# Read-out point of the prefill products in the third step of a GRU kernel with a background Strassen-Winograd input projection

A Trainium2 kernel in Tile, reviewed for correctness before it was run.

## The reference

~~~python
import numpy as np
import jax
import jax.numpy as jnp
def _softmax(x, axis=-1):
    return jax.nn.softmax(x, axis=axis)
def _gelu(x):
    return jax.nn.gelu(x, approximate=True)
def _silu(x):
    return jax.nn.silu(x)
def _sigmoid(x):
    return jax.nn.sigmoid(x)
def _layernorm(x, axis=-1, eps=1e-05):
    m = jnp.mean(x, axis=axis, keepdims=True)
    v = jnp.var(x, axis=axis, keepdims=True)
    return (x - m) / jnp.sqrt(v + eps)
def _scatter_add(tgt, idx, src, axis=0):
    return tgt.at[idx].add(src)
def _segment_sum(src, seg, n):
    return jax.ops.segment_sum(src, seg, n)
kernel_name = 'mk_cond_resid_d1_seqx_r2_fb1bed'
def setup_inputs(seed: int=0):
    np.random.seed(seed)
    _w = jnp.asarray
    def _rec_inputs():
        import jax
        import jax.numpy as jnp
        _rk = jax.random.key(seed)
        x = -0.000125 + 0.9999 * jax.random.normal(jax.random.fold_in(_rk, 1), (64, 128, 512), jnp.float32)
        _lenS = 128 - jax.random.randint(jax.random.fold_in(_rk, 7), (64,), 0, max(1, 128 // 4) + 1, jnp.int32)
        _lenS2 = 128 - jax.random.randint(jax.random.fold_in(_rk, 8), (64,), 0, max(1, 128 // 4) + 1, jnp.int32)
        cond_1024 = -0.00493535 + 1.00056 * jax.random.normal(jax.random.fold_in(_rk, 11), (64, 512), jnp.float32)
        return (x, cond_1024)
    x, cond_1024 = _rec_inputs()
    def _L0_cond_setup():
        import jax, jax.numpy as jnp
        import numpy as np
        INPUT_DIM = 512
        HIDDEN_DIM = 512
        CHUNK_SIZE = 4
        def _linear_params(key, fan_in, fan_out):
            kw, kb = jax.random.split(key)
            bound = 1.0 / np.sqrt(fan_in)
            W = jax.random.uniform(kw, (fan_in, fan_out), jnp.float32, -bound, bound)
            b = jax.random.uniform(kb, (fan_out,), jnp.float32, -bound, bound)
            return (W, b)
        def _gru_forward(x, h0, Wz, bz, Wr, br, Wh, bh, Wp, bp):
            B, T, D = x.shape
            t = jnp.arange(T)
            do_prop = ((t + 1) % CHUNK_SIZE == 0) & (t < T - 1)
            xs = jnp.transpose(x, (1, 0, 2))
            def step(h, inp):
                x_t, prop = inp
                comb = jnp.concatenate([x_t, h], axis=-1)
                z = jax.nn.sigmoid(comb @ Wz + bz)
                r = jax.nn.sigmoid(comb @ Wr + br)
                comb2 = jnp.concatenate([x_t, r * h], axis=-1)
                h_cand = jnp.tanh(comb2 @ Wh + bh)
                h_new = (1.0 - z) * h + z * h_cand
                h_next = jnp.where(prop, jnp.tanh(h_new @ Wp + bp), h_new)
                return (h_next, h_new)
            _, ys = jax.lax.scan(step, h0, (xs, do_prop))
            return jnp.transpose(ys, (1, 0, 2))
        key = jax.random.key(seed)
        ks = jax.random.split(key, 6)
        x = jax.random.normal(ks[0], (64, 256, INPUT_DIM), jnp.float32)
        h0 = jax.random.normal(ks[1], (64, HIDDEN_DIM), jnp.float32)
        Wz, bz = _linear_params(ks[2], INPUT_DIM + HIDDEN_DIM, HIDDEN_DIM)
        Wr, br = _linear_params(ks[3], INPUT_DIM + HIDDEN_DIM, HIDDEN_DIM)
        Wh, bh = _linear_params(ks[4], INPUT_DIM + HIDDEN_DIM, HIDDEN_DIM)
        Wp, bp = _linear_params(ks[5], HIDDEN_DIM, HIDDEN_DIM)
        return {'x': x, 'h0': h0, 'Wz': Wz, 'bz': bz, 'Wr': Wr, 'br': br, 'Wh': Wh, 'bh': bh, 'Wp': Wp, 'bp': bp}
    _L0_cond_all = _L0_cond_setup()
    _L0_cond_in = {k: v for k, v in _L0_cond_all.items() if k in ('Wz', 'bz', 'Wr', 'br', 'Wh', 'bh', 'Wp', 'bp')}
    del _L0_cond_all
    return {'x': x, 'cond_1024': cond_1024, 'L0_cond_Wz': _L0_cond_in['Wz'], 'L0_cond_bz': _L0_cond_in['bz'], 'L0_cond_Wr': _L0_cond_in['Wr'], 'L0_cond_br': _L0_cond_in['br'], 'L0_cond_Wh': _L0_cond_in['Wh'], 'L0_cond_bh': _L0_cond_in['bh'], 'L0_cond_Wp': _L0_cond_in['Wp'], 'L0_cond_bp': _L0_cond_in['bp']}
def reference(x, cond_1024, L0_cond_Wz, L0_cond_bz, L0_cond_Wr, L0_cond_br, L0_cond_Wh, L0_cond_bh, L0_cond_Wp, L0_cond_bp):
    import jax
    import jax.numpy as jnp
    def _L0_cond_ref(x, h0, Wz, bz, Wr, br, Wh, bh, Wp, bp):
        import jax, jax.numpy as jnp
        import numpy as np
        INPUT_DIM = 512
        HIDDEN_DIM = 512
        CHUNK_SIZE = 4
        def _linear_params(key, fan_in, fan_out):
            kw, kb = jax.random.split(key)
            bound = 1.0 / np.sqrt(fan_in)
            W = jax.random.uniform(kw, (fan_in, fan_out), jnp.float32, -bound, bound)
            b = jax.random.uniform(kb, (fan_out,), jnp.float32, -bound, bound)
            return (W, b)
        def _gru_forward(x, h0, Wz, bz, Wr, br, Wh, bh, Wp, bp):
            B, T, D = x.shape
            t = jnp.arange(T)
            do_prop = ((t + 1) % CHUNK_SIZE == 0) & (t < T - 1)
            xs = jnp.transpose(x, (1, 0, 2))
            def step(h, inp):
                x_t, prop = inp
                comb = jnp.concatenate([x_t, h], axis=-1)
                z = jax.nn.sigmoid(comb @ Wz + bz)
                r = jax.nn.sigmoid(comb @ Wr + br)
                comb2 = jnp.concatenate([x_t, r * h], axis=-1)
                h_cand = jnp.tanh(comb2 @ Wh + bh)
                h_new = (1.0 - z) * h + z * h_cand
                h_next = jnp.where(prop, jnp.tanh(h_new @ Wp + bp), h_new)
                return (h_next, h_new)
            _, ys = jax.lax.scan(step, h0, (xs, do_prop))
            return jnp.transpose(ys, (1, 0, 2))
        return _gru_forward(x, h0, Wz, bz, Wr, br, Wh, bh, Wp, bp)
    x = x + _L0_cond_ref(x, cond_1024, L0_cond_Wz, L0_cond_bz, L0_cond_Wr, L0_cond_br, L0_cond_Wh, L0_cond_bh, L0_cond_Wp, L0_cond_bp)
    return x
_drawn_inputs = setup_inputs
def setup_inputs(seed=0):
    import zlib
    import numpy as np
    out = dict(_drawn_inputs(seed))
    spreads = {}
    factors = {'L0_cond_bz': 28.431,
     'L0_cond_Wr': 23.515,
     'L0_cond_br': 64.0,
     'L0_cond_bh': 4.394,
     'L0_cond_bp': 7.723}
    for name, (base, spread) in spreads.items():
        noise = np.random.default_rng([zlib.crc32(name.encode()), seed]).standard_normal(out[name].shape)
        drawn = base * np.exp(spread * noise) if base else spread * noise
        out[name] = jnp.asarray(drawn.astype(out[name].dtype))
    for name, factor in factors.items():
        out[name] = (out[name] * factor).astype(out[name].dtype)
    return out
~~~

## The kernel before

This version deadlocked:

~~~text
DeadlockException: Deadlock detected!
Tile cp_3_714 (needed by I-715, InstTensorTensor from kernel.py::315) is waiting for a slot of tag 'cp1' of pool 'one' (bufs=1); all of that tag's slots are held by cp_1_365.
If the tiles on a line above must be live at the same time, raise bufs= for their tag or give some of them another tag.
  line 636, in kernel: with _tile.TileContext(nc) as tc:
~~~

~~~python
from contextlib import ExitStack
import concourse.bass as bass
import concourse.tile as tile
from concourse import mybir
from concourse.bass import ts
from concourse.masks import make_identity
from concourse._compat import with_exitstack
F32 = mybir.dt.float32
BF16 = mybir.dt.bfloat16
U16 = mybir.dt.uint16
AF = mybir.ActivationFunctionType
PSUM = bass.MemoryType.PSUM
@with_exitstack
def kernel_body(
    ctx: ExitStack,
    tc: tile.TileContext,
    x: bass.AP,
    h0: bass.AP,
    Wz: bass.AP,
    bz: bass.AP,
    Wr: bass.AP,
    br: bass.AP,
    Wh: bass.AP,
    bh: bass.AP,
    Wp: bass.AP,
    bp: bass.AP,
    out: bass.AP,
):
    nc = tc.nc
    B, T, D = x.shape
    H = h0.shape[1]
    P = 128
    S = 2
    N = H // S
    C = N // P
    K = D // P
    Q4 = 4
    CHUNK = 4
    FIRST = 2
    R, Z, H_ = range(3)
    assert B * S == P and D == H and T % 8 == 0
    const = ctx.enter_context(tc.tile_pool(name="const", bufs=1))
    xrp = ctx.enter_context(tc.tile_pool(name="xr", bufs=2))
    one = ctx.enter_context(tc.tile_pool(name="one", bufs=1))
    xtp = ctx.enter_context(tc.tile_pool(name="xt", bufs=2))
    mbp = ctx.enter_context(tc.tile_pool(name="mb", bufs=3))
    two = ctx.enter_context(tc.tile_pool(name="two", bufs=2))
    ps_c = ctx.enter_context(tc.tile_pool(name="ps_c", bufs=1, space=PSUM))
    ps_tr = ctx.enter_context(tc.tile_pool(name="ps_tr", bufs=2, space=PSUM))
    ctx.enter_context(tc.manual_schedule())
    ident = const.tile([P, P], F32, name="ident")
    make_identity(nc, ident)
    ones = const.tile([1, B], F32, name="ones")
    nc.gpsimd.memset(ones, 1.0)
    ident16 = const.tile([P, P], BF16, name="ident16")
    nc.vector.tensor_copy(ident16, ident)
    wx = const.tile([P, K, 3, H], F32, name="wx")
    wh = [const.tile([P, K, H], F32, name=f"wh_{i}") for i in range(3)]
    wp = const.tile([P, K, H], F32, name="wp")
    tw = {n: const.tile([P, S, S, 3, P], F32, name=f"tw_{n}") for n in (2, 3, 4)}
    tt = const.tile([P, 7, 3, S, 3, P // 2], F32, name="tt")
    gates_in = (Wr, Wz, Wh)
    bias_row = tt.rearrange("p a b c d e -> p (a b c d e)")[0:1, : 4 * H].rearrange(
        "p (i n) -> p i n", i=4
    )
    def load_x(tile_, t0, n, j=0):
        for s in range(S):
            nc.sync.dma_start(
                out=tile_[s * B : (s + 1) * B, j : j + n, :], in_=x[:, t0 : t0 + n, ts(s, N)]
            )
    def load_w(wt, w, k0, k1, eng):
        eng.dma_start(
            out=wt[:, k0:k1, :],
            in_=w[k0 * P : k1 * P, :].rearrange("(k p) n -> p k n", p=P),
        )
    xr = {}
    def new_xr(g):
        xr[g] = xrp.tile([P, Q4, N], F32, tag="xr", name=f"xr_{g}")
    for i, b in enumerate((br, bh, bz, bp)):
        nc.scalar.dma_start(out=bias_row[:, i, :], in_=b.rearrange("(o n) -> o n", o=1))
    h_init = two.tile([P, N], F32, tag="h", name="h_init")
    new_xr(0)
    load_x(xr[0], 0, 2)
    for i in range(3):
        for k in (0, 2):
            load_w(wx[:, :, i, :], gates_in[i], k, k + 2, nc.sync if k == 0 else nc.scalar)
        if i == 0:
            for s in range(S):
                nc.scalar.dma_start(out=h_init[s * B : (s + 1) * B, :], in_=h0[:, ts(s, N)])
    for i in range(3):
        for k in (0, 2):
            load_w(wh[i], gates_in[i][D:, :], k, k + 2, nc.sync)
        if i == 0:
            load_x(xr[0], 2, 2, 2)
    dummy = const.tile([1, 1], F32, name="dummy")
    nc.scalar.activation(dummy, ones[:, 0:1], AF.Sigmoid)
    new_xr(1)
    load_x(xr[1], 4, 4)
    early = {}
    for g in (2, 3):
        early[g] = mbp.tile([P, 2, 2, 3, P], F32, tag="mb", name=f"early_{g}").rearrange(
            "p a b c d -> p (a b c d)"
        )[:, : Q4 * N].rearrange("p (t n) -> p t n", t=Q4)
    load_x(early[2], 8, 4)
    load_w(wp, Wp, 0, 4, nc.sync)
    load_x(early[3], 12, 4)
    rc = ps_c.tile([P, 2, N], F32, name="rc")
    zp = ps_c.tile([P, 2, N], F32, name="zp")
    slots = (rc[:, 0, :], zp[:, 0, :], rc[:, 1, :])
    slot_p = zp[:, 1, :]
    scratch = [ps_c.tile([P, 2 * N], F32, name=f"scratch_{n}") for n in "qrax"]
    q_ps, r_ps, a_ps, x_ps = (
        s[:, : 6 * P // 2].rearrange("p (m g u) -> p m g u", m=2, g=3) for s in scratch
    )
    bias = const.tile([P, C, 4, P], F32, name="bias")
    def cut(ps):
        return ps.rearrange("p (c n) -> p c n", c=C)
    for a, ps in enumerate((rc, zp)):
        for s in range(S):
            nc.tensor.matmul(
                ps[s * B : (s + 1) * B, :, :],
                lhsT=ones,
                rhs=bias_row[:, 2 * a : 2 * a + 2, ts(s, N)],
                start=True,
                stop=True,
            )
    for i, ps in ((R, slots[R]), (H_, slots[H_]), (Z, slots[Z]), (3, slot_p)):
        nc.vector.tensor_copy(bias[:, :, i, :], cut(ps))
    bias0 = bias[:, 0, 0:3, :]
    bias_d = const.tile([P, 3, P], F32, name="bias_d")
    nc.gpsimd.tensor_sub(bias_d, bias[:, 1, 0:3, :], bias0)
    def products(ps, lhs, rhs, start=False):
        for s in range(S):
            nc.tensor.matmul(
                ps[s * B : (s + 1) * B],
                lhsT=lhs,
                rhs=rhs(s),
                start=start,
                stop=True,
                skip_group_check=True,
            )
    def product(ps, lT, w, k, start=False):
        s0, c0 = divmod(k, C)
        products(ps, lT[:, c0, ts(s0, B)], lambda s: w[:, k, ts(s, N)], start)
    ORDER = [s * C + c for c in range(C) for s in range(S)]
    def copy(eng, dst, src):
        (eng.copy if eng is nc.scalar else eng.tensor_copy)(dst, src)
    def turn(src, dst, c, name, eng):
        pt = ps_tr.tile([P, 2, P], BF16, tag="tr", name=f"{name}_ps{c}")
        for s in range(S):
            words = src[:, c * P + s * B : c * P + (s + 1) * B].bitcast(BF16)
            for w in range(2):
                nc.tensor.transpose(
                    pt[s * B : (s + 1) * B, w, :],
                    words.rearrange("p (n w) -> p w n", w=2)[:, w, :],
                    ident16,
                )
        copy(
            eng,
            dst[:, c, :].bitcast(U16).rearrange("p (n w) -> p n w", w=2),
            pt.bitcast(U16).rearrange("p w n -> p n w"),
        )
    def new_T(tag, name):
        return two.tile([P, C, P], F32, tag=tag, name=name)
    xT = {}
    xs = {}
    xw = {}
    xv = {}
    def new_xT(g):
        if g not in xT:
            xT[g] = xtp.tile([P, Q4, C, P], F32, tag="xT", name=f"xT_{g}")
    def turn_x(t, eng=nc.vector):
        g, i = divmod(t, Q4)
        new_xT(g)
        src = xr[g] if g < 2 else early[g]
        for c in range(C):
            turn(src[:, i, :], xT[g][:, i], c, f"xT_{t}", eng)
    def load_xs(g):
        if g * Q4 < T:
            xs[g] = one.tile([P, Q4, N], F32, tag="xs", name=f"xs_{g}")
            load_x(xs[g], g * Q4, Q4)
    def words_x(g, i):
        if g * Q4 >= T:
            return
        if g not in xw:
            xw[g] = one.tile([P, Q4, 2, N], U16, tag="xw", name=f"xw_{g}")
        nc.gpsimd.tensor_copy(
            xw[g][:, i], xs[g][:, i, :].bitcast(U16).rearrange("p (n w) -> p w n", w=2)
        )
    def planes_x(g):
        if g * Q4 >= T:
            return
        xv[g] = one.tile([P, Q4, 2, C, P], U16, tag="xv", name=f"xv_{g}")
        nc.sync.dma_start_transpose(
            out=xv[g].rearrange("p t w c n -> p (t w c) n"),
            in_=xw[g].rearrange("p t w n -> p (t w n)"),
        )
    def join_x(g, i):
        if g * Q4 >= T:
            return
        new_xT(g)
        nc.scalar.copy(
            xT[g][:, i].bitcast(U16).rearrange("p c (n w) -> p w c n", w=2), xv[g][:, i]
        )
    def outer(kb, nb, ka):
        return wx[:, ka * C + kb, :, :].rearrange("p g (s n u) -> p n s g u", s=S, n=C)[:, nb]
    OPERAND = {
        1: lambda ka: outer(0, 0, ka),
        2: lambda ka: outer(1, 0, ka),
        3: lambda ka: outer(1, 1, ka),
        4: lambda ka: tw[4][:, ka],
        5: lambda ka: outer(0, 1, ka),
        6: lambda ka: tw[2][:, ka],
        7: lambda ka: tw[3][:, ka],
    }
    def inner(i, ka, na):
        return OPERAND[i](ka)[:, :, :, ts(na, P // 2)]
    def factor(i, j):
        return {
            1: lambda: inner(i, 0, 0),
            2: lambda: inner(i, 1, 0),
            3: lambda: inner(i, 1, 1),
            4: lambda: tt[:, i - 1, 2],
            5: lambda: inner(i, 0, 1),
            6: lambda: tt[:, i - 1, 0],
            7: lambda: tt[:, i - 1, 1],
        }[j]()
    def sum_outer():
        for ka in range(S):
            nc.vector.tensor_sub(tw[3][:, ka], outer(1, 1, ka), outer(0, 1, ka))
            nc.vector.tensor_add(tw[2][:, ka], tw[3][:, ka], outer(0, 0, ka))
            nc.vector.tensor_sub(tw[4][:, ka], outer(1, 0, ka), tw[2][:, ka])
    def sum_outer_1():
        for ka in range(S):
            nc.vector.tensor_sub(outer(0, 1, ka), outer(0, 1, ka), outer(0, 0, ka))
    def sum_inner(i, eng):
        eng.tensor_sub(tt[:, i - 1, 1], inner(i, 1, 1), inner(i, 0, 1))
        eng.tensor_add(tt[:, i - 1, 0], tt[:, i - 1, 1], inner(i, 0, 0))
        eng.tensor_sub(tt[:, i - 1, 2], inner(i, 1, 0), tt[:, i - 1, 0])
    def sum_inner_1(i, eng):
        eng.tensor_sub(inner(i, 0, 1), inner(i, 0, 1), inner(i, 0, 0))
    sx = {}
    def four(dst, top, low):
        half = B
        left, right = (lambda v: v[..., :half]), (lambda v: v[..., half:])
        nc.gpsimd.tensor_add(dst[0], left(low), right(low))
        nc.gpsimd.tensor_sub(dst[1], dst[0], left(top))
        nc.gpsimd.tensor_sub(dst[2], left(top), left(low))
        nc.gpsimd.tensor_sub(dst[3], right(top), dst[1])
    def sum_raw12(g):
        v = xT[g]
        sx[g, 12] = one.tile([P, 4, C, B], F32, tag="s12r", name=f"s12r_{g}")
        four([sx[g, 12][:, n] for n in range(4)], v[:, 0], v[:, 1])
    def sum_raw4(g):
        v = xT[g]
        sx[g, 4] = one.tile([P, 4, B], F32, tag="s4r", name=f"s4r_{g}")
        four([sx[g, 4][:, n] for n in range(4)], v[:, 2, 1], v[:, 3, 1])
    def sum_s12(g):
        v = xT[g]
        o = sx[g, "o12"] = one.tile([P, 2, 2, P], F32, tag="o12", name=f"o12_{g}")
        nc.gpsimd.tensor_add(o[:, 0], v[:, 2:4, 0, :], v[:, 2:4, 1, :])
        nc.gpsimd.tensor_sub(o[:, 1], o[:, 0], v[:, 0:2, 0, :])
        s = sx[g, 56] = one.tile([P, 4, 2, B], F32, tag="s56", name=f"s56_{g}")
        four([s[:, n] for n in range(4)], o[:, :, 0], o[:, :, 1])
    def sum_s34(g):
        v = xT[g]
        o = sx[g, "o34"] = one.tile([P, 2, 2, P], F32, tag="o34", name=f"o34_{g}")
        nc.gpsimd.tensor_sub(o[:, 0], v[:, 0:2, 0, :], v[:, 2:4, 0, :])
        nc.gpsimd.tensor_sub(o[:, 1], v[:, 0:2, 1, :], sx[g, "o12"][:, 1])
        s = sx[g, 73] = one.tile([P, 4, 2, B], F32, tag="s73", name=f"s73_{g}")
        four([s[:, n] for n in range(4)], o[:, :, 0], o[:, :, 1])
    def lhs(g, i, j):
        if i in (1, 2):
            rows, s = (xT[g][:, 0, i - 1], xT[g][:, 1, i - 1]), lambda n: sx[g, 12][:, n, i - 1]
        elif i == 4:
            rows, s = (xT[g][:, 2, 1], xT[g][:, 3, 1]), lambda n: sx[g, 4][:, n]
        else:
            key, tab, n0 = {
                5: ("o12", 56, 0), 6: ("o12", 56, 1), 7: ("o34", 73, 0), 3: ("o34", 73, 1)
            }[i]
            o = sx[g, key][:, n0]
            rows, s = (o[:, 0], o[:, 1]), lambda n: sx[g, tab][:, n, n0]
        if j in (1, 2):
            return rows[0][:, ts(j - 1, B)]
        if j == 4:
            return rows[1][:, ts(1, B)]
        return s({5: 0, 6: 1, 7: 2, 3: 3}[j])
    cp = {}
    G = {}
    def new_cp(q):
        if q not in cp:
            cp[q] = one.tile([P, C, 2, 3, P], F32, tag=f"cp{q % 2}", name=f"cp_{q}")
            for b in range(2):
                G[2 * q + b] = cp[q][:, :, b]
    def seed(i, t):
        if t < T:
            nc.scalar.copy(cut(slots[i]), G[t][:, :, i, :])
    queue = []
    pending = []
    def fill(n):
        for _ in range(min(n, len(queue))):
            unit, end = queue.pop(0)
            unit()
            if end is not None:
                pending.append(end)
    def read_out():
        while pending:
            pending.pop(0)()
    def plain(t):
        first, second = scratch[:2] if t % 2 == 0 else scratch[2:]
        regions = (first[:, :N], first[:, N:], second[:, :N])
        g, i = divmod(t, Q4)
        def end():
            new_cp(t // 2)
            nc.vector.tensor_add(
                G[t][:, :, 0:2, :],
                first.rearrange("p (g c n) -> p c g n", g=2, c=C),
                bias[:, :, 0:2, :],
            )
            nc.vector.tensor_add(G[t][:, :, 2, :], cut(second[:, :N]), bias[:, :, 2, :])
        units = [
            lambda e=e, k=k: product(
                regions[e], xT[g][:, i], wx[:, :, e, :], k, k == ORDER[0] and e != Z
            )
            for e in range(3)
            for k in ORDER
        ]
        return [(u, None) for u in units[:-1]] + [(units[-1], end)]
    MB = {}
    def batch(n, ms):
        def region(ps, m):
            return ps[:, m].rearrange("p g u -> p (g u)")
        def unit(ps, m, j, start):
            g, i = ms[m]
            products(
                region(ps, m), lhs(g, i, j), lambda s: factor(i, j)[:, s], start and m == 0
            )
        def units(ps, j, start):
            return [lambda m=m: unit(ps, m, j, start) for m in range(2)]
        def blocks():
            return MB[n].rearrange("p m b g (a u) -> p m b a g u", a=2)
        def end_1():
            MB[n] = mbp.tile([P, 2, 2, 3, P], F32, tag="mb", name=f"mb_{ms[0][0]}_{ms[0][1]}")
            for m, (g, i) in enumerate(ms):
                M[g, i] = MB[n][:, m]
            T2[n] = one.tile([P, 2, 3, P // 2], F32, tag="cx", name=f"cx_{ms[0][0]}_{ms[0][1]}")
            q1 = one.tile([P, 2, 3, P // 2], F32, tag="cq", name=f"cq_{ms[0][0]}_{ms[0][1]}")
            nc.scalar.copy(T2[n], x_ps)
            nc.scalar.copy(q1, q_ps)
            nc.vector.tensor_add(T2[n], r_ps, T2[n])
            nc.vector.tensor_add(blocks()[:, :, 0, 0], a_ps, q1)
        def end_2():
            q2 = one.tile([P, 2, 3, P // 2], F32, tag="cq", name=f"cq2_{ms[0][0]}_{ms[0][1]}")
            nc.scalar.copy(q2, q_ps)
            nc.vector.tensor_add(blocks()[:, :, 0, 1], r_ps, q2)
            nc.vector.tensor_add(blocks()[:, :, 1, 0], x_ps, q2)
            nc.vector.tensor_add(blocks()[:, :, 1, 1], q_ps, T2[n])
        free = units(a_ps, 2, True)
        one_ = units(q_ps, 1, True) + units(r_ps, 5, True) + units(x_ps, 7, True)
        two_ = units(x_ps, 4, False) + units(q_ps, 6, False) + units(r_ps, 3, False)
        seq = [(u, None) for u in free + one_ + two_]
        seq[7] = (seq[7][0], end_1)
        seq[13] = (seq[13][0], end_2)
        return seq
    M = {}
    T2 = {}
    def batches(g):
        if g * Q4 >= T:
            return []
        ms = [(g, i) for i in (1, 2, 6, 5, 7, 3, 4)] + [(g + 1, i) for i in (1, 6, 2, 5, 3, 7, 4)]
        return sum((batch((g, n), ms[2 * n : 2 * n + 2]) for n in range(7)), [])
    def flat(v):
        return v.rearrange("p b g u -> p (b g u)")
    def add(dst, a, b):
        nc.gpsimd.tensor_add(dst, a, b)
    def with_bias(g, i, v):
        m = M[g, i].rearrange("p b g u -> p b (g u)")
        nc.gpsimd.tensor_add(
            m, m, v.rearrange("p g u -> p (g u)").unsqueeze(1).to_broadcast([P, 2, 3 * P])
        )
    def c_block(g, a, nb):
        new_cp(2 * g + a)
        return flat(cp[2 * g + a][:, nb])
    def m_(g, i):
        return flat(M[g, i])
    def outer_1(g):
        with_bias(g, 1, bias0)
    def outer_c11(g):
        add(c_block(g, 0, 0), m_(g, 1), m_(g, 2))
    def outer_u1(g):
        add(m_(g, 6), m_(g, 6), m_(g, 1))
    def outer_5(g):
        with_bias(g, 5, bias_d)
        add(c_block(g, 0, 1), m_(g, 6), m_(g, 5))
    def outer_c12(g):
        add(c_block(g, 0, 1), c_block(g, 0, 1), m_(g, 3))
    def outer_u2(g):
        add(m_(g, 7), m_(g, 7), m_(g, 6))
    def outer_c22(g):
        add(c_block(g, 1, 1), m_(g, 7), m_(g, 5))
    def outer_c21(g):
        add(c_block(g, 1, 0), m_(g, 7), m_(g, 4))
    PLACES = (
        (6, 8, 6), (2, 6), (6, 6), (2, 6), (6, 8, 6), (2, 6), (2, 6), (6, 8),
    )
    turn_x(0)
    turn_x(1)
    h = h_init
    hT = new_T("hT", "hT_init")
    first = [
        [lambda e=e, k=k: product(slots[e], xT[0][:, 0], wx[:, :, e, :], k) for k in ORDER]
        for e in range(3)
    ]
    second = plain(1)
    for e in range(3):
        queue.extend(second[4 * e : 4 * e + 4])
        for n in range(4):
            first[e][n]()
            fill(1)
        if e == 0:
            for c in range(C):
                turn(h, hT, c, "hT_init", nc.vector)
    read_out()
    sum_outer()
    for i in (1, 2, 3, 6, 7, 4):
        sum_inner(i, nc.gpsimd)
        if i > 3:
            sum_inner_1(i, nc.gpsimd)
    for t in range(T):
        g, j = divmod(t, Q4)
        prop = j == CHUNK - 1 and t < T - 1
        last = t == T - 1
        pair, u = divmod(t - 3, 8)
        even, odd = FIRST + 2 * pair, FIRST + 2 * pair + 1
        here = pair >= 0 and even * Q4 < T
        places = PLACES[u]
        if t < 3:
            queue.extend(plain(2 * t + 2) + plain(2 * t + 3))
            places = (12, 12)
        elif t == 3:
            queue.extend(batches(FIRST))
            places = (8, 8, 6)
        elif u == 7:
            queue.extend(batches(even + 2))
        for k in ORDER:
            product(slots[R], hT, wh[R], k)
        if t == 0:
            turn_x(2)
            turn_x(3)
        elif t == 1:
            turn_x(6)
            turn_x(7)
        elif t == 2:
            turn_x(10)
            turn_x(11)
        elif t in (3, 4):
            turn_x(2 * t + 6)
            turn_x(2 * t + 7)
        read_out()
        if u == 0 and pair >= 1:
            outer_u2(odd - 2)
        if t == 3:
            for i in (1, 2, 3):
                sum_inner_1(i, nc.vector)
        rh = two.tile([P, N], F32, tag="rh", name=f"rh_{t}")
        for c in range(C):
            pr = slots[R][:, ts(c, P)]
            nc.scalar.activation(pr, pr, AF.Sigmoid)
            nc.vector.tensor_mul(rh[:, ts(c, P)], pr, h[:, ts(c, P)])
        for k in ORDER[: 2 if last else K]:
            product(slots[Z], hT, wh[Z], k)
        rhT = new_T("rhT", f"rhT_{t}")
        for c in range(C):
            turn(rh, rhT, c, f"rhT_{t}", nc.vector)
        if last:
            for k in ORDER[2:]:
                product(slots[Z], hT, wh[Z], k)
        z = two.tile([P, N], F32, tag="z", name=f"z_{t}")
        keep = two.tile([P, N], F32, tag="keep", name=f"keep_{t}")
        nc.scalar.activation(z, slots[Z], AF.Sigmoid)
        nc.scalar.activation(slots[Z], slots[Z], AF.Sigmoid, scale=-1.0)
        nc.vector.tensor_mul(keep, slots[Z], h)
        seed(R, t + 1)
        seed(Z, t + 1)
        if prop:
            nc.scalar.copy(cut(slot_p), bias[:, :, 3, :])
        if last:
            nc.gpsimd.tensor_add(xr[g][:, j, :], xr[g][:, j, :], keep)
        fill(places[0])
        for k in ORDER:
            product(slots[H_], rhT, wh[H_], k)
        read_out()
        if pair >= 0:
            for n in range(2):
                if u in (5, 6):
                    join_x(even + 2, 2 * (u - 5) + n)
                elif u in (1, 3) and pair >= 1:
                    join_x(odd, u - 1 + n)
        h_new = two.tile([P, N], F32, tag="h", name=f"h_{t}")
        for c in range(C):
            pc = slots[H_][:, ts(c, P)]
            nc.scalar.activation(pc, pc, AF.Tanh)
            nc.vector.tensor_mul(pc, pc, z[:, ts(c, P)])
            if last:
                o = xr[g][:, j, ts(c, P)]
                nc.vector.tensor_add(o, pc, o)
                continue
            nc.vector.tensor_add(h_new[:, ts(c, P)], pc, keep[:, ts(c, P)])
        seed(H_, t + 1)
        fill(places[1] - 3 if places[1] > 6 else 4)
        h = h_new
        if not last:
            hT = new_T("hT", f"hT_{t}")
            turn(h, hT, 0, f"hT_{t}", nc.vector)
            fill(1)
            turn(h, hT, 1, f"hT_{t}", nc.scalar)
        fill(2 if places[1] > 6 else 1)
        if t == 2:
            sum_outer_1()
        if t == 3:
            sum_inner(5, nc.vector)
            sum_inner_1(5, nc.vector)
        if prop:
            for k in ORDER:
                product(slot_p, hT, wp, k)
            read_out()
            h = two.tile([P, N], F32, tag="hprop", name=f"hprop_{t}")
            for c in range(C):
                nc.scalar.activation(h[:, ts(c, P)], slot_p[:, ts(c, P)], AF.Tanh)
            fill(places[2] - 2)
            hT = new_T("hT", f"hpT_{t}")
            for c in range(C):
                turn(h, hT, c, f"hpT_{t}", (nc.vector, nc.scalar)[c])
            fill(2)
        if t == 0:
            turn_x(4)
            turn_x(5)
        elif t == 1:
            turn_x(8)
            turn_x(9)
        if pair >= 0:
            if u == 0 and pair >= 1:
                outer_c22(odd - 2)
                outer_c21(odd - 2)
            if here:
                if u == 0:
                    sum_s34(even)
                    outer_1(even)
                elif u == 1:
                    outer_c11(even)
                    sum_raw12(odd)
                elif u == 2:
                    outer_u1(even)
                    outer_5(even)
                    sum_raw4(even)
                elif u == 3:
                    outer_c12(even)
                    outer_u2(even)
                    outer_c22(even)
                    sum_s12(odd)
                elif u == 4:
                    outer_c21(even)
                    outer_1(odd)
                    sum_s34(odd)
                elif u == 5:
                    outer_u1(odd)
                    outer_c11(odd)
                    sum_raw4(odd)
                elif u == 7:
                    outer_5(odd)
                    outer_c12(odd)
        if u == 7 and pair >= -1 and (even + 2) * Q4 < T:
            sum_raw12(even + 2)
            sum_s12(even + 2)
        if pair >= 0:
            if u in (1, 2):
                for n in range(2):
                    words_x(even + 2, 2 * (u - 1) + n)
            if u in (5, 6):
                for n in range(2):
                    words_x(odd + 2, 2 * (u - 5) + n)
        if not last:
            nc.gpsimd.tensor_add(xr[g][:, j, :], xr[g][:, j, :], h_new)
        n = 0
        if t >= T - CHUNK:
            n = {T - 2: 3, T - 1: 1}.get(t, 0)
        elif j == Q4 - 1:
            n = 4
        if n:
            for s in range(S):
                eng = nc.scalar if last and s else nc.sync
                eng.dma_start(
                    out=out[:, t - n + 1 : t + 1, ts(s, N)],
                    in_=xr[g][s * B : (s + 1) * B, j - n + 1 : j + 1, :],
                )
        if j == 1 and g >= 1 and (g + 1) * Q4 < T:
            new_xr(g + 1)
            load_x(xr[g + 1], (g + 1) * Q4, Q4)
        if t == 0:
            load_xs(4)
        if pair >= 0:
            if u == 3:
                planes_x(even + 2)
                load_xs(odd + 2)
            elif u == 6:
                planes_x(odd + 2)
                load_xs(even + 4)
_INS = [
    "x",
    "cond_1024",
    "L0_cond_Wz",
    "L0_cond_bz",
    "L0_cond_Wr",
    "L0_cond_br",
    "L0_cond_Wh",
    "L0_cond_bh",
    "L0_cond_Wp",
    "L0_cond_bp",
]
_OUTS = [((64, 128, 512), "float32")]
def kernel(**inputs):
    import numpy as _np
    import concourse.bacc as _bacc
    import concourse.tile as _tile
    from concourse import mybir as _mybir
    from concourse.bass_utils import run_bass_kernel_spmd as _run
    nc = _bacc.Bacc("TRN2", target_bir_lowering=False, num_devices=1)
    arrays, args = {}, []
    for name in _INS:
        a = _np.ascontiguousarray(inputs[name])
        arrays[f"in_{name}_dram"] = a
        args.append(nc.dram_tensor(f"in_{name}_dram", a.shape, _mybir.dt.from_np(a.dtype), kind="ExternalInput").ap())
    for i, (shape, dtype) in enumerate(_OUTS):
        dt = _mybir.dt.from_np(_np.dtype(dtype))
        args.append(nc.dram_tensor(f"out_{i}_dram", shape, dt, kind="ExternalOutput").ap())
    with _tile.TileContext(nc) as tc:
        kernel_body(tc, *args)
    r = _run(nc, [arrays], core_ids=[0])
    got = tuple(r.results[0][f"out_{i}_dram"] for i in range(len(_OUTS)))
    return got[0]
~~~

## The change

The kernel runs a 128-step GRU in fp32. It computes the input projections of later steps in the gaps of the recurrence: plainly for steps 1 to 7, then by a two-level Winograd scheme over groups of four steps. Finished projections live in pair tiles `cp_q` that alternate between two single-slot tags. The change lets step 2 collect the projection of step 6 only after step 3's candidate seed has been copied out of `cp_1`, so that `cp_3` can take that slot.

~~~diff
--- before.py
+++ after.py
@@ -488,9 +488,10 @@
             nc.gpsimd.tensor_add(xr[g][:, j, :], xr[g][:, j, :], keep)
         fill(places[0])
         for k in ORDER:
             product(slots[H_], rhT, wh[H_], k)
-        read_out()
+        if t != 2:
+            read_out()
         if pair >= 0:
             for n in range(2):
                 if u in (5, 6):
                     join_x(even + 2, 2 * (u - 5) + n)
@@ -506,8 +507,9 @@
                 nc.vector.tensor_add(o, pc, o)
                 continue
             nc.vector.tensor_add(h_new[:, ts(c, P)], pc, keep[:, ts(c, P)])
         seed(H_, t + 1)
+        read_out()
         fill(places[1] - 3 if places[1] > 6 else 4)
         h = h_new
         if not last:
             hT = new_T("hT", f"hT_{t}")
~~~

## The check

The check is the build for the chip, then a run in the instruction-level simulator with its race detector on. The run must end, and the outputs must be finite and agree with the reference within bounds. The ways it can end:

A. it passes
B. a data race: two accesses to the same memory (SBUF, PSUM or DRAM) that nothing orders, a PSUM bank conflict among them
C. a semaphore race: a wait that different increments can meet, or an increment or clear that is not ordered with a wait and can change what the wait sees
D. deadlock or hang: instructions wait on each other for ever, whether the build finds the cycle, the simulator stops, or the run times out
E. NaN or inf turns up in an output or on the way
F. wrong values: finite, but they differ from the reference by more than the check allows
G. a read of memory that was never written or still holds another tile's data, or an access out of bounds
H. the build refuses the kernel: no space, an operand or instruction that the hardware rules do not allow, or a check of the builder such as low-precision accumulation
I. the chip stops the program with an error

## The review, before the run

**Slots of `cp0` and `cp1` (the reported deadlock).** `cp_1` holds G[2] and G[3]. Its last reader is `seed(H_, t + 1)` at t=2.

At t=2, `fill(12)` issues all 12 units of `plain(6)`, so its `end`, which calls `new_cp(3)`, is pending. The old read-out put that vector add ahead of the vector ops which the seed must wait for. Now `if t != 2` skips it, and the new `read_out()` stands after the seed. Vector waits for ACT, and ACT waits only for earlier vector work.

The remaining allocations, each against the last seed of the tile it replaces:
- `cp_2`: after the H products of t=1; G[1] last seeded at t=0.
- `cp_4`: end of t=4 (`outer_c11`); G[5] seeded at t=4.
- `cp_5`: end of t=6 (`outer_c22`); G[7] at t=6.
- `cp_6`: end of t=8; G[9] at t=8.
- `cp_7`: end of t=11; G[11] at t=10.
- `cp_8`, `cp_9`: ends of t=12 and t=14, the same pattern with period 8.

**Other steps.** Nothing calls `fill` between the two read-outs, so the new one is empty when t is not 2.

**Scratch banks.** At t=2 the delayed `end` reads scratch q and r. The next fill, 9+1+2 units of `plain(7)`, writes a and x. `plain(7)` is read out at t=3 before `fill(8)` restarts `a_ps`.

**Batch read-outs.** `end_1` must run after unit 8 of 14, and `end_2` no later than two free units into the next batch. Cumulative units from t=3 are 8, 16, 22 / 24, 30 / 36, 42 / 44, 50 / 56, 64, 70 / 72, 78 / 80, 86 / 92, 100. Each 14n+8 is met exactly. Each 14n+14 is met or overshot by 2 units, which touch only `a_ps`. The period closes at 98+2.

**`mb` (3 slots).** `early_2` is last read at t=2 and `early_3` at t=4. The later tiles get slots at t=7 (MB[0] last used t=5), t=7 (MB[1], t=6), t=9 (MB[2], t=7), t=10 (MB[3], t=8) and t=11. That last one needs MB[4]'s M[3,6], whose final reader `outer_u2(odd - 2)` comes earlier in t=11.

**Other single slots.** `s12r`, `s4r`, `o12`, `s56`, `o34`, `s73`, `cx` and `cq` have their last reader before the next writer. `xv_5` at t=9 follows `join_x(4, …)` in the same step. `xs` and `xw` follow their words and planes.

**xT (2 slots).** xT[2] replaces xT[0] at t=1 after `plain(3)`. xT[3] replaces xT[1] at t=3 after `plain(7)`. xT[4] comes at t=8 after batch 3.

**In-place weights.** `sum_outer_1` at t=2 follows the last unit of `plain(7)`. `sum_inner_1` for 1 to 3 precedes batch 0. `sum_inner(5)` follows only j=2 units, which use a block that it leaves alone.

**PSUM.** rc, zp, four scratch banks and two transpose banks make 8. The slots get their written-bits from the bias matmuls and are never started again, so seeds accumulate. As the Trainium skill's "PSUM — Partial Sum Buffer" page states, a start clears the bits of the whole bank over its quadrants. Here only m=0 starts, and m=1 then overwrites. No vector op reads two PSUM tensors.

**Algebra.** Sums S1–S4, factors T1–T3 with T4 negated, and C11–C22 agree with Winograd at both levels. `bias0` goes in through M1, and `bias_d` through M5 for the second column block.

**Tail.** Guards at T stop `batches(32)`, `join_x(33)` and loads past group 31. C21 and C22 of group 31 are done at t=123. Output slices cover 124–126, then 127.

**Numerics.** All products are fp32. Two Winograd levels lose a few bits against an R preactivation of order ten, and the recurrence looks contractive.

**SBUF.** About 203 KB per partition, under the roughly 208 KiB usable.

**Least trust.** The slot chain after t=2, which the earlier build never got past, especially MB at t=11 with no slack. The count holds there.

Chances: A 86%, B 2%, C 1%, D 5%, E 1%, F 3%, G 1%, H 1%, I 0%.

Forecast: A.

## The result

The version passed the check. It also gave the right result on a Trainium2 chip.

## Why

**The slot of tag `cp1`.** The earlier build decides this point. It stopped with `cp_3` waiting for the only slot of `cp1`, held by `cp_1`, and apart from moving one read-out this version is the same code.

In code order, `cp_1` (the holder) comes first. It carries G[2] and G[3], and step 2 copies G[3] out with three seeds. `seed(R, t + 1)` and `seed(Z, t + 1)` stand before `fill(places[0])`; `seed(H_, t + 1)` stands after the tanh loop.

`cp_3` (the waiter) is first written by the `end` of `plain(6)`. `plain(2t+2)` is queued at t=2, and `fill(12)` issues all 12 of its units, so that `end` is pending at once. The old `read_out()` after the H products therefore put the write to `cp_3` before the last read of `cp_1`.

That closed a cycle. The add waited for the slot. Behind it on Vector stood `nc.vector.tensor_mul(pc, pc, z[:, ts(c, P)])` and the add into `h_new`. The seed overwrites the same PSUM slot, so it had to wait for them, and `cp_1` could not be freed before that seed. Now Vector finishes the h update, ScalarE seeds, and the add follows.

**Why only step 2.** `plain(2t+2)` opens pair t+1, and its tag was last used by pair t-1, whose last seed falls at step 2t-2. For t=1 that is step 0, already past. For t=2 it is step 2 itself. For t=0 there is no earlier holder.

**The second `read_out()`.** Between the two calls there is no `fill`, so outside t=2 the new call finds `pending` empty. At t=2 the postponed `end` reads scratch q and r. No unit is issued between `fill(12)` and the new call, so nothing overwrites q and r in between; the next units, 9+1+2 of `plain(7)`, come after it and write a and x.

**Batch partials from t=3.** `end_1` hangs on `seq[7]`, and `seq[8]` already adds product 4 onto `x_ps`. The running unit counts hit 8, 22, 36, 50, 64, 78 and 92 exactly at the end of a run of fills that a read-out follows. Had the new call been placed behind the next `fill`, with the old one removed at every step, the first batch at t=3 would have copied `x_ps` with later products in it: finite wrong values and no message (not run).

**Accumulation without a start.** The slots rc and zp are started once, by the bias matmuls, which cover both banks on both partition halves. Later `product` calls on these slots add onto the bias of those matmuls at step 0, and afterwards onto what `seed` or the bias copy into `slot_p` put there. In `plain`, the condition `k == ORDER[0] and e != Z` keeps the Z region from starting again in the bank where R has already accumulated. A start there would clear R's bits; R is already complete by then, but the same slip in `batch` (m=1 starting too) would clear the bits of m=0 before its second round, which would overwrite instead of add (not run).

**Transposes.** They write 2-byte elements in unit-step runs of 128 into `ps_tr`, whose banks hold no accumulator.

**Not settled.** No run shows whether a read-out placed just before `seed(H_, t + 1)` would also have built. The margin of the fp32 Winograd results against the bounds is not shown, nor how much slack the other single-slot tags have.

## On a chip

By the Trainium skill's page "PSUM — Partial Sum Buffer", a kernel inherits the written-bits that an earlier kernel left, and a start that clears another group's bits gives wrong numbers without an error. Here the bias matmuls and the first unit of each scratch bank start their banks (the code), and the run on a Trainium2 chip gave the right result. That the result would be the same after any other kernel on that core rests on the code.

## The review in hindsight

The forecast was right. The step that decided it is "`cp_1` holds G[2] and G[3]. Its last reader is `seed(H_, t + 1)` at t=2", joined to the count that `fill(12)` makes the `end` of `plain(6)` pending in that same step. From there the review saw that the old order put the add "ahead of the vector ops which the seed must wait for", and that the new order leaves no way back from ScalarE to the add.

It then closed two doubts that a moved read-out opens: that the second call is empty at other steps, and that the delayed `end` reads banks the next fill does not write. It also carried the count past the point where the earlier build had stopped, for `cp`, `mb` and `xT`, and that part was where a second deadlock could have been.

The weaker lines are the ones without work shown: "agree with Winograd at both levels" and "the recurrence looks contractive" are statements, not checks. The pass bears out the result but not a margin.

## What to carry to other kernels

When a build reports a tile waiting for a slot, find the holder's last use, read or write, and the waiter's first writer in code order, then, where `tc.manual_schedule()` fixes the engine's order as here, list the instructions that stand behind the waiter on its engine and that the last use needs. A fix that moves the writer later must be checked for at least three things: that it now stands after what the last use depends on, that its own sources are not overwritten in the stretch it was moved across, and that nothing in that stretch reads what it writes. The report here named one blocked slot, and a build that stops there shows nothing of later ones, so count the later uses of that tag and of the other tags as well.
